# A change to a kernel

A Trainium2 kernel in raw Bass. Each change is traced through the code before it is run; then its result is given, and at the end why.

## The inputs

From the reference program:

~~~python
kernel_name = 'mk_gnn_preln_d2_gnn_r32_da72ae'
_drawn_inputs = setup_inputs
def setup_inputs(seed: int=0):
    np.random.seed(seed)
    _w = jnp.asarray
    def _rec_inputs():
        import jax
        import jax.numpy as jnp
        _gk = jax.random.key(seed)
        x = -0.0002928 + 1 * jax.random.normal(jax.random.fold_in(_gk, 1), (256, 512), jnp.float32)
        src = jax.random.randint(jax.random.fold_in(_gk, 2), (8192,), 0, 256, jnp.int32)
        dst = jax.random.randint(jax.random.fold_in(_gk, 3), (8192,), 0, 256, jnp.int32)
        _o = jnp.argsort(dst, stable=True)
        src = src[_o]
        dst = dst[_o]
        return (x, src, dst)
    x, src, dst = _rec_inputs()
    def _L0_gnn_setup():
        import jax, jax.numpy as jnp
        import numpy as np
        N = 256
        D = 512
        E = 8192
        STEPS = 3
        key = jax.random.key(seed)
        k1, k2, k3 = jax.random.split(key, 3)
        x = jax.random.normal(k1, (N, D), dtype=jnp.float32)
        edge_index = jax.random.randint(k2, (2, E), 0, N, dtype=jnp.int32)
        W = jax.random.normal(k3, (D, D), dtype=jnp.float32) / np.sqrt(D)
        b = jnp.zeros((D,), dtype=jnp.float32)
        diffusion_weights = jnp.ones((STEPS + 1,), dtype=jnp.float32) / (STEPS + 1)
        return {'x': x, 'edge_index': edge_index, 'W': W, 'b': b, 'diffusion_weights': diffusion_weights}
    _L0_gnn_all = _L0_gnn_setup()
    _L0_gnn_in = {k: v for k, v in _L0_gnn_all.items() if k in ('W', 'b', 'diffusion_weights')}
    del _L0_gnn_all
    def _L1_gnn_setup():
        import jax, jax.numpy as jnp
        import numpy as np
        NUM_NODES = 256
        NUM_EDGES = 8192
        IN_C = 512
        OUT_C = 512
        key = jax.random.key(seed)
        k1, k2, k3, k4 = jax.random.split(key, 4)
        x = jax.random.normal(k1, (NUM_NODES, IN_C), dtype=jnp.float32)
        edge_index = jax.random.randint(k2, (2, NUM_EDGES), 0, NUM_NODES, dtype=jnp.int64)
        W = jax.random.normal(k3, (OUT_C, IN_C), dtype=jnp.float32) * (1.0 / np.sqrt(IN_C))
        b = jax.random.normal(k4, (OUT_C,), dtype=jnp.float32) * 0.01
        return {'x': x, 'edge_index': edge_index, 'W': W, 'b': b}
    _L1_gnn_all = _L1_gnn_setup()
    _L1_gnn_in = {k: v for k, v in _L1_gnn_all.items() if k in ('W', 'b')}
    del _L1_gnn_all
    return {'x': x, 'src': src, 'dst': dst, 'L0_gnn_W': _L0_gnn_in['W'], 'L0_gnn_b': _L0_gnn_in['b'], 'L0_gnn_diffusion_weights': _L0_gnn_in['diffusion_weights'], 'L1_gnn_W': _L1_gnn_in['W'], 'L1_gnn_b': _L1_gnn_in['b']}
def setup_inputs(seed=0):
    import zlib
    import numpy as np
    out = dict(_drawn_inputs(seed))
    spreads = {'L0_gnn_b': (0.0, 0.1), 'L0_gnn_diffusion_weights': (0.25, 0.6)}
    factors = {'L1_gnn_b': 6.683}
    for name, (base, spread) in spreads.items():
        noise = np.random.default_rng([zlib.crc32(name.encode()), seed]).standard_normal(out[name].shape)
        drawn = base * np.exp(spread * noise) if base else spread * noise
        out[name] = jnp.asarray(drawn.astype(out[name].dtype))
    for name, factor in factors.items():
        out[name] = (out[name] * factor).astype(out[name].dtype)
    return out
~~~

## The kernel

This version passes the check below.

~~~python
from contextlib import ExitStack
import concourse.bass as bass
from concourse import mybir
F32 = mybir.dt.float32
BF16 = mybir.dt.bfloat16
FP16 = mybir.dt.float16
FP8 = mybir.dt.float8e5
I32 = mybir.dt.int32
U16 = mybir.dt.uint16
ALU = mybir.AluOpType
ACT = mybir.ActivationFunctionType
P = 128
EPS = 1e-5
def gnn_kernel(nc: bass.Bass, x, src, dst, w0, b0, dw, w1, b1, out):
    N, D = x.shape
    E = src.shape[0]
    NB = N // P
    DB = D // P
    CH = E // P
    SIZES = [CH // 8] * 7 + [CH // 16] * 2
    BATCHES = [slice(sum(SIZES[:b]), sum(SIZES[:b + 1])) for b in range(len(SIZES))]
    NBATCH = len(BATCHES)
    GROUP_OF = [0, 0, 0, 1, 1, 1, 2, 2, 2]
    NG = GROUP_OF[-1] + 1
    FOLD = 4096.0
    ONE8, FOLD8 = 60.0, 108.0
    ROUND = 1.5 * 2.0 ** 23 * FOLD
    assert NB == 2 and NG == 3 and len(GROUP_OF) == NBATCH
    edges = [P * sum(n for n, group in zip(SIZES, GROUP_OF) if group == g) for g in range(NG)]
    assert sum(SIZES) == CH and max(edges) < FOLD and edges[-1] <= FOLD / 2
    HALF = D // 2
    WARMUP = 36
    SCALE = 256.0
    SA, SB = 8, 16
    TA, TB = 8, 8
    with ExitStack() as ctx:
        def sb(name, shape, dt):
            return ctx.enter_context(nc.sbuf_tensor(name, shape, dt))
        def sem(name):
            return ctx.enter_context(nc.semaphore(name))
        bank = [ctx.enter_context(nc.psum_tensor(f"bank{i}", [P, 512], F32)) for i in range(8)]
        count_ps = [bank[0], bank[1], bank[2]]
        h0T_ps = [bank[2], bank[3]]
        h_ps = [bank[4], bank[5]]
        sym_ps = [bank[6], bank[7]]
        m2_ps = [bank[6], bank[7]]
        m3_ps = [bank[0], bank[1]]
        small_ps = bank[7]
        z_ps = [bank[6], bank[4], bank[0], bank[1]]
        w1T_ps = [bank[2], bank[3], bank[0], bank[1]]
        g_ps = [bank[4], bank[5], bank[6], bank[7]]
        PIECES = [(0, slice(0, D // 2), bank[2]), (0, slice(D // 2, D), bank[3]), (1, slice(0, D // 2), bank[4]),
                  (1, slice(D // 2, D - P), bank[5]), (1, slice(D - P, D), bank[6])]
        idx = sb("idx", [P, 2, CH], I32)
        x_sb = sb("x_sb", [P, NB, D], F32)
        w0_sb = sb("w0_sb", [P, DB, D], F32)
        w1_sb = sb("w1_sb", [P, DB, D], F32)
        b0_row = sb("b0_row", [P, D], F32)
        b1_row = sb("b1_row", [P, D], F32)
        dw_sb = sb("dw_sb", [P, 4], F32)
        iota_lo = sb("iota_lo", [P, SB], U16)
        iota_hi = sb("iota_hi", [P, SA, 2], U16)
        ident = sb("ident", [P, P], F32)
        ident_bf = sb("ident_bf", [P, P], BF16)
        eye = sb("eye", [P, NB, N], BF16)
        ones = sb("ones", [P, 1], BF16)
        eps = sb("eps", [P, 1], F32)
        field = sb("field", [P, 4, CH, 2], U16)
        parity = sb("parity", [P, 2, CH, 2], U16)
        upper = sb("upper", [P, CH, 2], BF16)
        byte_s = sb("byte_s", [P, CH, 2], BF16)
        shift_d = sb("shift_d", [P, CH, 2], BF16)
        byte_d = sb("byte_d", [P, CH, 2], BF16)
        hi_s = sb("hi_s", [P, CH, SA, 2], BF16)
        lo_s = sb("lo_s", [P, CH, SB], BF16)
        lov_s = sb("lov_s", [P, CH, SB], BF16)
        hi_d = sb("hi_d", [P, CH, TA, 2], BF16)
        lo_d = sb("lo_d", [P, CH, TB], BF16)
        lov_d = sb("lov_d", [P, CH, TB], BF16)
        hot_s = sb("hot_s", [P, CH, N // 2], U16)
        hot_d = sb("hot_d", [P, CH, P // 2], U16)
        rounded = sb("rounded", [P, NG, N], F32)
        seen = sb("seen", [P, NG, NB, N], BF16)
        prior = sb("prior", [P, NB, N], BF16)
        own = seen[:, NG - 1]
        prior_eye = sb("prior_eye", [P, NB, N], BF16)
        total = sb("total", [P, NB, N], BF16)
        absent = sb("absent", [P, NB, N], BF16)
        loop = sb("loop", [P, NB, N], BF16)
        adj = sb("adj", [P, NB, N], BF16)
        rowsum = sb("rowsum", [P, NB], F32)
        deg256 = sb("deg256", [P, NB], F32)
        e256 = sb("e256", [P, NB], F32)
        e_hi = sb("e_hi", [P, NB], FP16)
        e_lo = sb("e_lo", [P, NB], F32)
        einv = sb("einv", [P, NB], F32)
        ea = sb("ea", [P, 2, NB, N], FP16)
        em = sb("em", [P, 2, NB, N], FP16)
        w0deg = sb("w0deg", [P, NB], F32)
        dws = sb("dws", [P, 2], F32)
        diag_w0 = sb("diag_w0", [P, NB, P], F32)
        adj_w1 = sb("adj_w1", [P, NB, N], F32)
        poly_b = sb("poly_b", [P, NB, N], F32)
        poly = sb("poly", [P, NB, N], F32)
        deg = sb("deg", [P, NB], F32)
        droot = sb("droot", [P, NB], F32)
        dinv = sb("dinv", [P, NB], F32)
        dpart = sb("dpart", [P, 3, NB], BF16)
        drest = sb("drest", [P, 2, NB], F32)
        rowsq = sb("rowsq", [P, NB], F32)
        dscale = sb("dscale", [P, NB], F32)
        dscaled = sb("dscaled", [P, NB], F32)
        dbias = sb("dbias", [P, NB], F32)
        igain = sb("igain", [P, NB], F32)
        dout = sb("dout", [P, NB], F32)
        beta = sb("beta", [P, NB], F32)
        scratch = sb("scratch", [P, 5, D], F32)
        negmean = sb("negmean", [P, 2, NB], F32)
        sumsq = sb("sumsq", [P, 2, NB], F32)
        std = sb("std", [P, NB], F32)
        rstd = sb("rstd", [P, NB], F32)
        usum = sb("usum", [P, 2], F32)
        stat1_sb = sb("stat1_sb", [P, 2, 6], F32)
        mv = sb("mv", [P, 2], F32)
        gain = sb("gain", [P, NB], F32)
        h0 = sb("h0", [P, NB, D], F32)
        h0T = sb("h0T", [P, NB, DB, P], F32)
        w1T = sb("w1T", [P, DB, D], F32)
        hw = sb("hw", [P, NB, D], F32)
        xd = sb("xd", [P, NB, D], F32)
        u = sb("u", [P, NB, D], F32)
        centred = sb("centred", [P, NB, D], F32)
        h1 = sb("h1", [P, 2, NB, D], FP16)
        gT = sb("gT", [P, DB, N], F32)
        x1 = sb("x1", [P, NB, D], F32)
        rest = sb("rest", [P, NB, D], F32)
        o_sb = sb("o_sb", [P, NB, D], F32)
        src_in, dst_in, dw_in, b0_in, b1_in = (sem(n) for n in ("src_in", "dst_in", "dw_in", "b0_in", "b1_in"))
        x_in = [sem(f"x_in{m}") for m in range(NB)]
        w0_in = [sem(f"w0_in{k}") for k in range(3)]
        w1_in = sem("w1_in")
        iota_ok, ident_ok, eye_ok, const_ok = (sem(n) for n in ("iota_ok", "ident_ok", "eye_ok", "const_ok"))
        zero_ok, identb_ok = sem("zero_ok"), sem("identb_ok")
        fields_ok, bytes_ok, halves_ok, lov_ok = (sem(n) for n in ("fields_ok", "bytes_ok", "halves_ok", "lov_ok"))
        parity_ok, act_bytes = sem("parity_ok"), sem("act_bytes")
        hot_ok = sem("hot_ok")
        counted, rounded_ok, seen_low, seen_high, prior_ok = (
            sem(n) for n in ("counted", "rounded_ok", "seen_low", "seen_high", "prior_ok"))
        negmean0, sumsq0, std0, rstd0, h0_ok = (sem(n) for n in ("negmean0", "sumsq0", "std0", "rstd0", "h0_ok"))
        h0T_done, h0T_ok, w1T_done, w1T_act, w1T_dve = (
            sem(n) for n in ("h0T_done", "h0T_ok", "w1T_done", "w1T_act", "w1T_dve"))
        hw_done, hw_ok = sem("hw_done"), sem("hw_ok")
        sym_done, adj_ok, deg256_ok, e256_ok, ehi_ok, elo_ok = (
            sem(n) for n in ("sym_done", "adj_ok", "deg256_ok", "e256_ok", "ehi_ok", "elo_ok"))
        eahi_act = sem("eahi_act")
        prior_eye_ok, total_ok, absent_ok, loop_ok = (
            sem(n) for n in ("prior_eye_ok", "total_ok", "absent_ok", "loop_ok"))
        eahi_ok, ealo_ok, einv_ok, m2_done, emhi_ok, emlo_ok, m3_done = (
            sem(n) for n in ("eahi_ok", "ealo_ok", "einv_ok", "m2_done", "emhi_ok", "emlo_ok", "m3_done"))
        diag_ok, adjw_ok, polya_ok, polyb_ok, poly_ok, w0deg_ok, dws_ok, xd_ok = (
            sem(n) for n in ("diag_ok", "adjw_ok", "polya_ok", "polyb_ok", "poly_ok", "w0deg_ok", "dws_ok", "xd_ok"))
        deg_done, deg_ok, droot_ok, dinv_ok, dpart_ok, beta_done, beta_ok, dscale_ok, rowsq_ok, dbias_ok, dout_ok = (
            sem(n) for n in ("deg_done", "deg_ok", "droot_ok", "dinv_ok", "dpart_ok", "beta_done", "beta_ok",
                             "dscale_ok", "rowsq_ok", "dbias_ok", "dout_ok"))
        z_done, u_ok, negmean1, sumsq1, stat1, mv1, igain_ok, gain_ok = (
            sem(n) for n in ("z_done", "u_ok", "negmean1", "sumsq1", "stat1", "mv1", "igain_ok", "gain_ok"))
        centred_act, centred_dve = sem("centred_act"), sem("centred_dve")
        h1hi_ok, h1lo_ok, g_done, gT_act, gT_dve = (sem(n) for n in ("h1hi_ok", "h1lo_ok", "g_done", "gT_act", "gT_dve"))
        x1_ok, rest_ok, o_done, o_ok, stored = (sem(n) for n in ("x1_ok", "rest_ok", "o_done", "o_ok", "stored"))
        block = ctx.enter_context(nc.Block())
        @block.sync
        def _(sp):
            sp.dma_start(idx[:, 0, :], src.rearrange("(p c) -> p c", p=P)).then_inc(src_in, 16)
            for m in range(NB):
                sp.dma_start(x_sb[:, m, :], x[m * P:(m + 1) * P, :]).then_inc(x_in[m], 16)
            w0_v = w0.rearrange("(k p) n -> p k n", p=P)
            for i, blocks in enumerate((slice(0, 1), slice(1, 2), slice(2, DB))):
                sp.dma_start(w0_sb[:, blocks], w0_v[:, blocks]).then_inc(w0_in[i], 16)
            sp.dma_start(b0_row[:], b0.rearrange("(a d) -> a d", a=1).broadcast_to([P, D])).then_inc(b0_in, 16)
            sp.dma_start(w1_sb[:], w1.rearrange("(k p) n -> p k n", p=P)).then_inc(w1_in, 16)
            sp.dma_start(b1_row[:], b1.rearrange("(a d) -> a d", a=1).broadcast_to([P, D])).then_inc(b1_in, 16)
            for i, (m, cols, _) in enumerate(PIECES):
                sp.wait_ge(o_ok, i + 1)
                sp.dma_start(out[m * P:(m + 1) * P, cols], o_sb[:, m, cols]).then_inc(stored, 16)
            sp.wait_ge(stored, 16 * len(PIECES))
        @block.gpsimd
        def _(pool):
            pool.memset(ident_bf[:], 0.0).then_inc(zero_ok, 1)
            pool.wait_ge(zero_ok, 1)
            pool.affine_select(ident_bf[:], ident_bf[:], pattern=[[1, P]], compare_op=ALU.not_equal, fill=1.0,
                               base=0, channel_multiplier=-1).then_inc(identb_ok, 1)
            pool.iota(iota_lo[:], [[1, SB]], base=0, channel_multiplier=0,
                      allow_small_or_imprecise_dtypes=True).then_inc(iota_ok, 1)
            pool.iota(iota_hi[:], [[1, SA], [0, 2]], base=0, channel_multiplier=0,
                      allow_small_or_imprecise_dtypes=True).then_inc(iota_ok, 1)
            pool.memset(ident[:], 0.0).then_inc(zero_ok, 1)
            pool.memset(eye[:], 0.0).then_inc(zero_ok, 1)
            pool.memset(ones[:], 1.0).then_inc(const_ok, 1)
            pool.memset(eps[:], EPS).then_inc(const_ok, 1)
            pool.wait_ge(zero_ok, 3)
            pool.affine_select(ident[:], ident[:], pattern=[[1, P]], compare_op=ALU.not_equal, fill=1.0,
                               base=0, channel_multiplier=-1).then_inc(ident_ok, 1)
            pool.affine_select(eye[:], eye[:], pattern=[[-P, NB], [1, N]], compare_op=ALU.not_equal, fill=1.0,
                               base=0, channel_multiplier=-1).then_inc(eye_ok, 1)
            pool.wait_ge(eye_ok, 1)
            pool.wait_ge(prior_ok, 1)
            pool.tensor_tensor(prior_eye[:], prior[:], eye[:], ALU.add).then_inc(prior_eye_ok, 1)
            pool.wait_ge(prior_eye_ok, 1)
            pool.wait_ge(seen_low, NG)
            pool.wait_ge(seen_high, NG)
            pool.tensor_tensor(total[:], own, prior_eye[:], ALU.add).then_inc(total_ok, 1)
            for m in range(NB):
                pool.wait_ge(adjw_ok, m + 1)
                pool.wait_ge(diag_ok, m + 1)
                own_cols = adj_w1[:, m, m * P:(m + 1) * P]
                pool.tensor_tensor(own_cols, own_cols, diag_w0[:, m], ALU.add).then_inc(polya_ok, 1)
            pool.tensor_tensor(rowsq[:], rowsum[:], rowsum[:], ALU.mult).then_inc(rowsq_ok, 1)
            pool.wait_ge(deg_ok, 1)
            pool.tensor_scalar(dscale[:], deg[:], SCALE ** -2, None, ALU.mult).then_inc(dscale_ok, 1)
            pool.wait_ge(rowsq_ok, 1)
            pool.wait_ge(dscale_ok, 1)
            pool.tensor_scalar(dscaled[:], dscale[:], 1.0 / D, None, ALU.mult)
            pool.tensor_tensor(dbias[:], rowsq[:], dscale[:], ALU.mult).then_inc(dbias_ok, 1)
            pool.wait_ge(dbias_ok, 1)
            pool.tensor_scalar(dbias[:], dbias[:], EPS, None, ALU.mult).then_inc(dbias_ok, 1)
            pool.wait_ge(dinv_ok, 1)
            pool.tensor_copy(dpart[:, 0], dinv[:]).then_inc(dpart_ok, 1)
            pool.tensor_scalar(dout[:], dinv[:], 1.0 / SCALE, None, ALU.mult).then_inc(dout_ok, 1)
            pool.wait_ge(dpart_ok, 1)
            pool.tensor_tensor(drest[:, 0], dinv[:], dpart[:, 0], ALU.subtract).then_inc(dpart_ok, 1)
            pool.wait_ge(dpart_ok, 2)
            pool.tensor_copy(dpart[:, 1], drest[:, 0]).then_inc(dpart_ok, 1)
            pool.wait_ge(dpart_ok, 3)
            pool.tensor_tensor(dpart[:, 2], drest[:, 0], dpart[:, 1], ALU.subtract).then_inc(dpart_ok, 1)
        @block.scalar
        def _(act):
            act.dma_start(idx[:, 1, :], dst.rearrange("(p c) -> p c", p=P)).then_inc(dst_in, 16)
            act.dma_start(dw_sb[:], dw.rearrange("(a d) -> a d", a=1).broadcast_to([P, 4])).then_inc(dw_in, 16)
            act.preload_act_table(ACT.Sqrt)
            act.wait_ge(parity_ok, 1)
            act.activation(shift_d[:], parity[:, 1], ACT.Copy, scale=255.0, bias=1.0).then_inc(act_bytes, 1)
            act.activation(byte_s[:], parity[:, 0], ACT.Copy, scale=255.0 * ONE8, bias=ONE8).then_inc(act_bytes, 1)
            def centre0(m):
                act.wait_ge(x_in[m], 16)
                act.activation(scratch[:, m], x_sb[:, m], ACT.Copy, scale=-1.0 / D,
                               accum_out=negmean[:, 0, m:m + 1]).then_inc(negmean0, 1)
                act.wait_ge(negmean0, m + 1)
                for c in range(2):
                    half = slice(c * HALF, (c + 1) * HALF)
                    act.activation(h0[:, m, half], x_sb[:, m, half], ACT.Relu,
                                   bias=negmean[:, 0, m:m + 1]).then_inc(h0_ok, 1)
            def deviation0(m):
                act.activation(scratch[:, NB + m], x_sb[:, m], ACT.Square, bias=negmean[:, 0, m:m + 1],
                               accum_out=sumsq[:, 0, m:m + 1]).then_inc(sumsq0, 1)
            def take_h0(m):
                for c in range(2):
                    act.wait_ge(h0T_done, 2 * m + c + 1)
                    act.activation(h0T[:, m, 2 * c:2 * c + 2].rearrange("p k n -> p (k n)"), h0T_ps[c][:, 0:2 * P],
                                   ACT.Copy).then_inc(h0T_ok, 1)
            centre0(0)
            take_h0(0)
            centre0(1)
            for m in range(NB):
                deviation0(m)
            act.wait_ge(sumsq0, NB)
            act.wait_ge(const_ok, 2)
            act.activation(std[:], sumsq[:, 0], ACT.Sqrt, scale=1.0 / D, bias=eps[:, 0:1]).then_inc(std0, 1)
            take_h0(1)
            def take_w1(k):
                act.wait_ge(w1T_done, k + 1)
                act.activation(w1T[:, k], w1T_ps[k][:, :], ACT.Copy).then_inc(w1T_act, 1)
            for g in range(NG):
                if g < NG - 1:
                    act.wait_ge(counted, g + 1)
                    act.activation(rounded[:, g], count_ps[g][:, 0:N], ACT.Copy, bias=ROUND).then_inc(rounded_ok, 1)
                act.wait_ge(rounded_ok, g + 1)
                act.activation(seen[:, g, 1], rounded[:, g], ACT.Copy, bias=-ROUND).then_inc(seen_high, 1)
            act.wait_ge(dw_in, 16)
            act.wait_ge(adj_ok, 1)
            act.activation(adj_w1[:, 0], adj[:, 0], ACT.Copy, scale=dw_sb[:, 1:2]).then_inc(adjw_ok, 1)
            act.wait_ge(adj_ok, NB)
            act.activation(w0deg[:], rowsum[:], ACT.Copy, scale=dw_sb[:, 0:1]).then_inc(w0deg_ok, 1)
            act.wait_ge(e256_ok, 1)
            act.activation(ea[:, 0, 1], adj[:, 1], ACT.Copy, scale=e256[:, 1:2]).then_inc(eahi_act, 1)
            act.activation(adj_w1[:, 1], adj[:, 1], ACT.Copy, scale=dw_sb[:, 1:2]).then_inc(adjw_ok, 1)
            def diagonal(m):
                act.activation(diag_w0[:, m], eye[:, m, m * P:(m + 1) * P], ACT.Copy,
                               scale=w0deg[:, m:m + 1]).then_inc(diag_ok, 1)
            act.wait_ge(eye_ok, 1)
            act.wait_ge(w0deg_ok, 1)
            diagonal(0)
            for m in range(NB):
                act.wait_ge(m2_done, m + 1)
                act.wait_ge(einv_ok, 1)
                act.activation(em[:, 0, m], m2_ps[m][:, 0:N], ACT.Copy, scale=einv[:, m:m + 1]).then_inc(emhi_ok, 1)
            diagonal(1)
            act.wait_ge(total_ok, 1)
            act.activation(absent[:], total[:], ACT.Relu, scale=-1.0, bias=1.0).then_inc(absent_ok, 1)
            act.wait_ge(absent_ok, 1)
            act.activation(loop[:], absent[:], ACT.Copy, scale=-1.0, bias=1.0).then_inc(loop_ok, 1)
            act.wait_ge(deg_ok, 1)
            act.activation(droot[:], deg[:], ACT.Sqrt).then_inc(droot_ok, 1)
            for m in range(NB):
                act.activation(xd[:, m], x_sb[:, m], ACT.Copy, scale=rowsum[:, m:m + 1]).then_inc(xd_ok, 1)
            def value(m, c):
                half = slice(c * HALF, (c + 1) * HALF)
                act.wait_ge(gain_ok, m + 1)
                if (m, c) == (0, 1):
                    act.wait_ge(centred_act, 1)
                else:
                    act.wait_ge(centred_dve, m + c + 1)
                act.activation(h1[:, 0, m, half], centred[:, m, half], ACT.Copy,
                               scale=gain[:, m:m + 1]).then_inc(h1hi_ok, 1)
            act.wait_ge(negmean1, 1)
            act.activation(scratch[:, 2 * NB], u[:, 0], ACT.Square, bias=negmean[:, 1, 0:1],
                           accum_out=sumsq[:, 1, 0:1]).then_inc(sumsq1, 1)
            act.wait_ge(dbias_ok, 2)
            act.wait_ge(sumsq1, 1)
            act.activation(igain[:, 0:1], sumsq[:, 1, 0:1], ACT.Sqrt, scale=dscaled[:, 0:1],
                           bias=dbias[:, 0:1]).then_inc(igain_ok, 1)
            act.activation(centred[:, 0, HALF:D], u[:, 0, HALF:D], ACT.Relu,
                           bias=negmean[:, 1, 0:1]).then_inc(centred_act, 1)
            value(0, 0)
            act.wait_ge(mv1, 1)
            act.activation(igain[:, 1:2], mv[:, 1:2], ACT.Sqrt, scale=dscale[:, 1:2],
                           bias=dbias[:, 1:2]).then_inc(igain_ok, 1)
            value(0, 1)
            value(1, 0)
            value(1, 1)
            def take_g(c):
                act.wait_ge(g_done, c + 1)
                act.activation(gT[:, c], g_ps[c][:, 0:N], ACT.Copy).then_inc(gT_act, 1)
            take_w1(0)
            take_g(0)
            take_w1(1)
            take_w1(2)
            take_g(2)
            for m in range(NB):
                act.activation(x1[:, m], u[:, m], ACT.Copy, scale=einv[:, m:m + 1]).then_inc(x1_ok, 1)
        @block.vector
        def _(dve):
            halves = idx[:].bitcast(U16).rearrange("p s (c t) -> p s c t", t=2)
            def low_half(s):
                return halves[:, s, :, 0:1].broadcast_to([P, CH, 2])
            def field_of(f, s, shift_by, mask):
                return dve.tensor_scalar(field[:, f], low_half(s), shift_by, mask,
                                         ALU.logical_shift_right, ALU.bitwise_and)
            def paired(ap, n):
                return ap.rearrange("p c (a t) -> p c a t", a=1).broadcast_to([P, CH, n, 2])
            def shared(ap, n):
                return ap.rearrange("p (c n) t -> p c n t", c=1).broadcast_to([P, CH, n, 2])
            def in_pairs(ap):
                return ap.rearrange("p c (n t) -> p c n t", t=2)
            dve.wait_ge(src_in, 16)
            dve.tensor_scalar(parity[:, 0], low_half(0), 1, None, ALU.bitwise_and)
            field_of(0, 0, 5, SA - 1)
            field_of(1, 0, 1, SB - 1)
            dve.wait_ge(dst_in, 16)
            dve.tensor_scalar(parity[:, 1], low_half(1), 1, None, ALU.bitwise_and).then_inc(parity_ok, 1)
            field_of(2, 1, 4, TA - 1)
            field_of(3, 1, 1, TB - 1)
            dve.tensor_scalar(upper[:], low_half(1), float(P), FOLD8 - ONE8, ALU.is_ge, ALU.mult).then_inc(fields_ok, 1)
            dve.wait_ge(fields_ok, 1)
            dve.wait_ge(iota_ok, 2)
            lo_table = iota_lo[:].rearrange("p (n t) -> p n t", t=2)
            dve.tensor_tensor(in_pairs(lo_d[:]), shared(lo_table[:, 0:TB // 2], TB // 2),
                              paired(field[:, 3], TB // 2), ALU.is_equal)
            dve.tensor_tensor(in_pairs(lo_s[:]), shared(lo_table, SB // 2),
                              paired(field[:, 1], SB // 2), ALU.is_equal).then_inc(halves_ok, 1)
            dve.wait_ge(act_bytes, 1)
            dve.scalar_tensor_tensor(byte_d[:], upper[:], ONE8, shift_d[:], ALU.add, ALU.mult).then_inc(bytes_ok, 1)
            dve.tensor_tensor(hi_d[:], shared(iota_hi[:], TA), paired(field[:, 2], TA), ALU.is_equal)
            dve.tensor_tensor(hi_s[:], shared(iota_hi[:], SA), paired(field[:, 0], SA), ALU.is_equal)
            dve.wait_ge(halves_ok, 1)
            dve.wait_ge(bytes_ok, 1)
            dve.tensor_tensor(in_pairs(lov_d[:]), in_pairs(lo_d[:]), paired(byte_d[:], TB // 2), ALU.mult)
            dve.wait_ge(act_bytes, 2)
            dve.tensor_tensor(in_pairs(lov_s[:]), in_pairs(lo_s[:]), paired(byte_s[:], SB // 2),
                              ALU.mult).then_inc(lov_ok, 1)
            def expand(hot, hi, lov, na, nb, b):
                c, n = BATCHES[b], SIZES[b]
                o = hot[:, c].rearrange("p c (a n t) -> p c a n t", a=na, t=2)
                i0 = hi[:, c].rearrange("p c a (n t) -> p c a n t", n=1).broadcast_to([P, n, na, nb // 2, 2])
                i1 = lov[:, c].rearrange("p c (a n t) -> p c a n t", a=1, t=2).broadcast_to([P, n, na, nb // 2, 2])
                return dve.tensor_tensor(o, i0, i1, ALU.mult)
            def batch(b):
                expand(hot_d, hi_d, lov_d, TA, TB, b)
                expand(hot_s, hi_s, lov_s, SA, SB, b).then_inc(hot_ok, 1)
            def decode_low(g):
                dve.wait_ge(rounded_ok, g + 1)
                dve.scalar_tensor_tensor(seen[:, g, 0], rounded[:, g], ROUND, count_ps[g][:, 0:N], ALU.subtract,
                                         ALU.not_equal).then_inc(seen_low, 1)
            def take_hw(m):
                dve.wait_ge(b0_in, 16)
                dve.wait_ge(rstd0, 1)
                dve.wait_ge(hw_done, m + 1)
                dve.scalar_tensor_tensor(hw[:, m], h_ps[m][:, :], rstd[:, m:m + 1], b0_row[:], ALU.mult,
                                         ALU.add).then_inc(hw_ok, 1)
            dve.wait_ge(lov_ok, 1)
            for b in range(NBATCH):
                batch(b)
            for g in range(NG - 1):
                decode_low(g)
            dve.wait_ge(seen_low, NG - 1)
            dve.wait_ge(seen_high, NG - 1)
            dve.tensor_tensor(prior[:], seen[:, 0], seen[:, 1], ALU.max).then_inc(prior_ok, 1)
            dve.wait_ge(counted, NG)
            dve.tensor_scalar(rounded[:, NG - 1], count_ps[NG - 1][:, 0:N], ROUND, None, ALU.add).then_inc(rounded_ok, 1)
            decode_low(NG - 1)
            dve.wait_ge(std0, 1)
            dve.reciprocal(rstd[:], std[:]).then_inc(rstd0, 1)
            dve.wait_ge(eye_ok, 1)
            for m in range(NB):
                dve.wait_ge(sym_done, m + 1)
                dve.scalar_tensor_tensor(adj[:, m], sym_ps[m][:, 0:N], 1.0, eye[:, m], ALU.min, ALU.add,
                                         accum_out=rowsum[:, m:m + 1]).then_inc(adj_ok, 1)
            dve.wait_ge(adj_ok, NB)
            dve.tensor_scalar(deg256[:], rowsum[:], 1.0, 1.0 / SCALE, ALU.max, ALU.mult).then_inc(deg256_ok, 1)
            dve.wait_ge(deg256_ok, 1)
            dve.reciprocal(e256[:], deg256[:]).then_inc(e256_ok, 1)
            dve.wait_ge(e256_ok, 1)
            dve.tensor_copy(e_hi[:], e256[:]).then_inc(ehi_ok, 1)
            dve.tensor_scalar(ea[:, 0, 0], adj[:, 0], e256[:, 0:1], None, ALU.mult).then_inc(eahi_ok, 1)
            dve.wait_ge(ehi_ok, 1)
            dve.tensor_tensor(e_lo[:], e256[:], e_hi[:], ALU.subtract).then_inc(elo_ok, 1)
            dve.wait_ge(elo_ok, 1)
            for m in range(NB):
                dve.tensor_scalar(ea[:, 1, m], adj[:, m], e_lo[:, m:m + 1], None, ALU.mult).then_inc(ealo_ok, 1)
            dve.tensor_scalar(einv[:], e256[:], 1.0 / SCALE, None, ALU.mult).then_inc(einv_ok, 1)
            dve.wait_ge(dw_in, 16)
            dve.tensor_scalar(dws[:], dw_sb[:, 2:4], 1.0 / SCALE, None, ALU.mult).then_inc(dws_ok, 1)
            take_hw(0)
            for m in range(NB):
                dve.wait_ge(emhi_ok, m + 1)
                dve.wait_ge(einv_ok, 1)
                dve.scalar_tensor_tensor(em[:, 1, m], m2_ps[m][:, 0:N], einv[:, m:m + 1], em[:, 0, m], ALU.mult,
                                         ALU.subtract).then_inc(emlo_ok, 1)
            dve.wait_ge(dws_ok, 1)
            for m in range(NB):
                dve.wait_ge(polya_ok, m + 1)
                dve.scalar_tensor_tensor(poly_b[:, m], m2_ps[m][:, 0:N], dws[:, 0:1], adj_w1[:, m], ALU.mult,
                                         ALU.add).then_inc(polyb_ok, 1)
            for m in range(NB):
                dve.wait_ge(m3_done, m + 1)
                dve.wait_ge(polyb_ok, m + 1)
                dve.scalar_tensor_tensor(poly[:, m], m3_ps[m][:, 0:N], dws[:, 1:2], poly_b[:, m], ALU.mult,
                                         ALU.add).then_inc(poly_ok, 1)
            dve.wait_ge(deg_done, 1)
            dve.tensor_scalar(deg[:], small_ps[:, 0:NB], 1e-30, None, ALU.max).then_inc(deg_ok, 1)
            take_hw(1)
            dve.wait_ge(droot_ok, 1)
            dve.reciprocal(dinv[:], droot[:]).then_inc(dinv_ok, 1)
            def norm_gain1(m):
                dve.wait_ge(igain_ok, m + 1)
                dve.reciprocal(gain[:, m:m + 1], igain[:, m:m + 1]).then_inc(gain_ok, 1)
            def centre(c):
                cols = slice(c * HALF, (c + 1) * HALF)
                dve.wait_ge(mv1, 1)
                dve.tensor_scalar(centred[:, 1, cols], u[:, 1, cols], mv[:, 0:1], 0.0, ALU.subtract,
                                  ALU.max).then_inc(centred_dve, 1)
            def remainder(m, c):
                cols = slice(c * HALF, (c + 1) * HALF)
                dve.wait_ge(gain_ok, m + 1)
                if (m, c) == (0, 1):
                    dve.wait_ge(centred_act, 1)
                else:
                    dve.wait_ge(centred_dve, m + c + 1)
                dve.wait_ge(h1hi_ok, 2 * m + c + 1)
                dve.scalar_tensor_tensor(h1[:, 1, m, cols], centred[:, m, cols], gain[:, m:m + 1], h1[:, 0, m, cols],
                                         ALU.mult, ALU.subtract).then_inc(h1lo_ok, 1)
            def join(m, c):
                cols = slice(c * HALF, (c + 1) * HALF)
                dve.wait_ge(xd_ok, m + 1)
                dve.wait_ge(z_done, 2 * m + c + 1)
                dve.scalar_tensor_tensor(u[:, m, cols], z_ps[2 * m + c][:, 0:HALF], 0.0, xd[:, m, cols], ALU.max,
                                         ALU.add, accum_out=usum[:, c:c + 1] if m == 0 else None).then_inc(u_ok, 1)
            def stats(c):
                cols = slice(c * HALF, (c + 1) * HALF)
                dve.wait_ge(u_ok, 2 + c + 1)
                dve.bn_stats(stat1_sb[:, c], u[:, 1, cols]).then_inc(stat1, 1)
            join(0, 0)
            join(0, 1)
            dve.wait_ge(u_ok, 2)
            dve.tensor_scalar(negmean[:, 1, 0:1], usum[:, 0:1], usum[:, 1:2], -1.0 / D, ALU.add,
                              ALU.mult).then_inc(negmean1, 1)
            join(1, 0)
            dve.wait_ge(negmean1, 1)
            dve.tensor_scalar(centred[:, 0, 0:HALF], u[:, 0, 0:HALF], negmean[:, 1, 0:1], 0.0, ALU.add,
                              ALU.max).then_inc(centred_dve, 1)
            stats(0)
            join(1, 1)
            norm_gain1(0)
            stats(1)
            dve.wait_ge(beta_done, 1)
            dve.tensor_tensor(beta[:], small_ps[:, 16:16 + NB], dinv[:], ALU.mult).then_inc(beta_ok, 1)
            dve.wait_ge(stat1, 2)
            dve.bn_aggr(mv[:], stat1_sb[:]).then_inc(mv1, 1)
            centre(0)
            centre(1)
            norm_gain1(1)
            remainder(0, 0)
            remainder(0, 1)
            remainder(1, 0)
            remainder(1, 1)
            for c in (1, 3):
                dve.wait_ge(g_done, c + 1)
                dve.tensor_copy(gT[:, c], g_ps[c][:, 0:N]).then_inc(gT_dve, 1)
            dve.wait_ge(w1T_done, 4)
            dve.tensor_copy(w1T[:, 3], w1T_ps[3][:, :]).then_inc(w1T_dve, 1)
            dve.wait_ge(b1_in, 16)
            dve.wait_ge(beta_ok, 1)
            dve.wait_ge(dout_ok, 1)
            for m in range(NB):
                dve.wait_ge(x1_ok, m + 1)
                dve.scalar_tensor_tensor(rest[:, m], b1_row[:], beta[:, m:m + 1], x1[:, m], ALU.mult,
                                         ALU.add).then_inc(rest_ok, 1)
            for i, (m, cols, ps) in enumerate(PIECES):
                dve.wait_ge(rest_ok, m + 1)
                dve.wait_ge(o_done, i + 1)
                dve.scalar_tensor_tensor(o_sb[:, m, cols], ps[:, 0:cols.stop - cols.start], dout[:, m:m + 1],
                                         rest[:, m, cols], ALU.mult, ALU.add).then_inc(o_ok, 1)
        @block.tensor
        def _(pe):
            def cols(m):
                return slice(m * P, (m + 1) * P)
            hot_s8 = hot_s[:].bitcast(FP8)
            hot_d8 = hot_d[:].bitcast(FP8)
            pe.wait_ge(identb_ok, 1)
            for _ in range(WARMUP):
                pe.matmul(sym_ps[0][:, 0:P], ident_bf[:], ident_bf[:], start=True, stop=True)
            def turn_h0(m):
                for c in range(2):
                    pe.wait_ge(h0_ok, 2 * m + c + 1)
                    if m > 0:
                        pe.wait_ge(h0T_ok, 2 * (m - 1) + c + 1)
                    for k in range(2):
                        last = pe.transpose(h0T_ps[c][:, cols(k)], h0[:, m, cols(2 * c + k)], ident[:])
                    last.then_inc(h0T_done, 1)
            def turn_w1(k):
                pe.wait_ge(w1_in, 16)
                if k < 2:
                    pe.wait_ge(h0T_ok, 2 + k + 1)
                else:
                    pe.wait_ge(u_ok, k + 1)
                for o in range(DB):
                    last = pe.transpose(w1T_ps[k][:, cols(o)], w1_sb[:, o, cols(k)], ident[:])
                last.then_inc(w1T_done, 1)
            def times_w0(m, k, columns=(slice(0, D),)):
                if k % 2 == 0:
                    pe.wait_ge(h0T_ok, 2 * m + k // 2 + 1)
                pe.wait_ge(w0_in[min(k, 2)], 16)
                for n in columns:
                    mm = pe.matmul(h_ps[m][:, n], h0T[:, m, k], w0_sb[:, k, n], start=(k == 0), stop=(k == DB - 1))
                if k == DB - 1:
                    mm.then_inc(hw_done, 1)
            def count(b):
                g = GROUP_OF[b]
                first, final = b == GROUP_OF.index(g), b == NBATCH - 1 - GROUP_OF[::-1].index(g)
                pe.wait_ge(hot_ok, b + 1)
                if g == NG - 1:
                    pe.wait_ge(h0T_ok, 3)
                chunks = range(BATCHES[b].start, BATCHES[b].stop)
                for c in chunks:
                    mm = pe.matmul(count_ps[g][:, 0:N], hot_d8[:, c, :], hot_s8[:, c, :],
                                   start=(first and c == chunks[0]), stop=(final and c == chunks[-1]))
                if final:
                    mm.then_inc(counted, 1)
            pe.wait_ge(ident_ok, 1)
            turn_h0(0)
            times_w0(0, 0)
            times_w0(0, 1)
            count(0)
            turn_h0(1)
            count(1)
            count(2)
            for b in range(3, 6):
                count(b)
            for b in range(6, NBATCH):
                count(b)
            def add_both(m, of, first, final):
                pe.matmul(sym_ps[m][:, 0:N], ident_bf[:], of[:, m], start=first, stop=False)
                for k in range(NB):
                    last = pe.matmul(sym_ps[m][:, cols(k)], of[:, k, cols(m)], ident_bf[:],
                                     start=False, stop=(final and k == NB - 1))
                return last
            times_w0(0, 2)
            pe.wait_ge(prior_ok, 1)
            for m in range(NB):
                add_both(m, prior, True, False)
            pe.wait_ge(seen_low, NG)
            pe.wait_ge(seen_high, NG)
            for m in range(NB):
                add_both(m, own, False, True).then_inc(sym_done, 1)
            times_w0(0, 3)
            times_w0(1, 0)
            pe.wait_ge(adj_ok, NB)
            for m in range(NB):
                for part, ready in ((0, eahi_ok), (1, ealo_ok)):
                    for k in range(NB):
                        if part == 0 and k == 1:
                            pe.wait_ge(eahi_act, 1)
                        else:
                            pe.wait_ge(ready, k + 1)
                        mm = pe.matmul(m2_ps[m][:, 0:N], adj[:, k, cols(m)], ea[:, part, k],
                                       start=(part == 0 and k == 0), stop=(part == 1 and k == NB - 1))
                mm.then_inc(m2_done, 1)
            times_w0(1, 1)
            for m in range(NB):
                for k in range(NB):
                    pe.wait_ge(emhi_ok, k + 1)
                    pe.matmul(m3_ps[m][:, 0:N], adj[:, k, cols(m)], em[:, 0, k], start=(k == 0), stop=False)
                    pe.wait_ge(emlo_ok, k + 1)
                    mm = pe.matmul(m3_ps[m][:, 0:N], adj[:, k, cols(m)], em[:, 1, k], start=False, stop=(k == NB - 1))
                mm.then_inc(m3_done, 1)
            times_w0(1, 2)
            pe.wait_ge(loop_ok, 1)
            pe.wait_ge(const_ok, 1)
            pe.wait_ge(polyb_ok, NB)
            for m in range(NB):
                for k in range(NB):
                    mm = pe.matmul(small_ps[:, m:m + 1], loop[:, k, cols(m)], ones[:], start=(k == 0), stop=(k == NB - 1))
            mm.then_inc(deg_done, 1)
            times_w0(1, 3)
            def diffuse(part, k):
                m, c = part // 2, part % 2
                pe.wait_ge(poly_ok, k + 1)
                pe.wait_ge(hw_ok, k + 1)
                mm = pe.matmul(z_ps[part][:, 0:HALF], poly[:, k, cols(m)], hw[:, k, c * HALF:(c + 1) * HALF],
                               start=(k == 0), stop=(k == NB - 1))
                if k == NB - 1:
                    mm.then_inc(z_done, 1)
            for part, k in ((0, 0), (1, 0), (2, 0), (0, 1), (1, 1), (2, 1), (3, 0), (3, 1)):
                diffuse(part, k)
            pe.wait_ge(dpart_ok, 4)
            for m in range(NB):
                for t in range(3):
                    for k in range(NB):
                        mm = pe.matmul(small_ps[:, 16 + m:17 + m], loop[:, k, cols(m)], dpart[:, t, k:k + 1],
                                       start=(t == 0 and k == 0), stop=(t == 2 and k == NB - 1))
            mm.then_inc(beta_done, 1)
            turn_w1(0)
            turn_w1(1)
            turn_w1(2)
            turn_w1(3)
            def gather(k):
                for c in range(DB):
                    for part, ready in ((0, h1hi_ok), (1, h1lo_ok)):
                        if c % 2 == 0:
                            pe.wait_ge(ready, 2 * k + c // 2 + 1)
                        mm = pe.matmul(g_ps[c][:, 0:N], h1[:, part, k, cols(c)], loop[:, k],
                                       start=(k == 0 and part == 0), stop=(k == NB - 1 and part == 1))
                    if k == NB - 1:
                        mm.then_inc(g_done, 1)
            pe.wait_ge(beta_ok, 1)
            gather(0)
            gather(1)
            def times_w1(i, k):
                m, n, ps = PIECES[i]
                mm = pe.matmul(ps[:, 0:n.stop - n.start], gT[:, k, cols(m)], w1T[:, k, n],
                               start=(k == 0), stop=(k == DB - 1))
                if k == DB - 1:
                    mm.then_inc(o_done, 1)
            for k in range(DB):
                pe.wait_ge((gT_act, gT_dve)[k % 2], k // 2 + 1)
                if k < 3:
                    pe.wait_ge(w1T_act, k + 1)
                else:
                    pe.wait_ge(w1T_dve, 1)
                for i in range(2):
                    if (k, i) == (0, 1):
                        pe.wait_ge(w1T_act, 2)
                    times_w1(i, k)
            for i in range(2, len(PIECES)):
                for k in range(DB):
                    times_w1(i, k)
_INS = ["x", "src", "dst", "L0_gnn_W", "L0_gnn_b", "L0_gnn_diffusion_weights", "L1_gnn_W", "L1_gnn_b"]
def kernel(**inputs):
    import numpy as _np
    import concourse.bacc as _bacc
    from concourse import mybir as _mybir
    from concourse.bass_utils import run_bass_kernel_spmd as _run
    nc = _bacc.Bacc("TRN2", target_bir_lowering=False, num_devices=1)
    arrays, args = {}, []
    for name in _INS:
        a = _np.ascontiguousarray(inputs[name])
        arrays[f"in_{name}_dram"] = a
        args.append(nc.dram_tensor(f"in_{name}_dram", a.shape, _mybir.dt.from_np(a.dtype), kind="ExternalInput").ap())
    out = nc.dram_tensor("out_0_dram", arrays["in_x_dram"].shape, _mybir.dt.float32, kind="ExternalOutput").ap()
    gnn_kernel(nc, *args, out)
    r = _run(nc, [arrays], core_ids=[0])
    return r.results[0]["out_0_dram"]
~~~

## The check

Each version is built for the chip and then run in the instruction-level simulator with its race detector on. The run must end, and the outputs must be finite and agree with the reference within bounds. A version can fail by a data race, a semaphore race, a deadlock, NaN or inf, wrong values, a read of memory that it has not written, or a refusal by the build. The simulator fills memory that was never written with NaN and refuses most reads of bytes that still belong to an earlier tile.

## Change 1, to the kernel above

~~~diff
--- before.py
+++ after.py
@@ -65,6 +65,7 @@
         eye = sb("eye", [P, NB, N], BF16)
         ones = sb("ones", [P, 1], BF16)
         eps = sb("eps", [P, 1], F32)
+        below_fold = sb("below_fold", [P, 1], F32)
         field = sb("field", [P, 4, CH, 2], U16)
         parity = sb("parity", [P, 2, CH, 2], U16)
         upper = sb("upper", [P, CH, 2], BF16)
@@ -106,7 +107,7 @@
         droot = sb("droot", [P, NB], F32)
         dinv = sb("dinv", [P, NB], F32)
         dpart = sb("dpart", [P, 3, NB], BF16)
-        drest = sb("drest", [P, 2, NB], F32)
+        drest = sb("drest", [P, NB], F32)
         rowsq = sb("rowsq", [P, NB], F32)
         dscale = sb("dscale", [P, NB], F32)
         dscaled = sb("dscaled", [P, NB], F32)
@@ -197,6 +198,7 @@
             pool.memset(eye[:], 0.0).then_inc(zero_ok, 1)
             pool.memset(ones[:], 1.0).then_inc(const_ok, 1)
             pool.memset(eps[:], EPS).then_inc(const_ok, 1)
+            pool.memset(below_fold[:], 1.0 - FOLD).then_inc(const_ok, 1)
             pool.wait_ge(zero_ok, 3)
             pool.affine_select(ident[:], ident[:], pattern=[[1, P]], compare_op=ALU.not_equal, fill=1.0,
                                base=0, channel_multiplier=-1).then_inc(ident_ok, 1)
@@ -227,11 +229,11 @@
             pool.tensor_copy(dpart[:, 0], dinv[:]).then_inc(dpart_ok, 1)
             pool.tensor_scalar(dout[:], dinv[:], 1.0 / SCALE, None, ALU.mult).then_inc(dout_ok, 1)
             pool.wait_ge(dpart_ok, 1)
-            pool.tensor_tensor(drest[:, 0], dinv[:], dpart[:, 0], ALU.subtract).then_inc(dpart_ok, 1)
+            pool.tensor_tensor(drest[:], dinv[:], dpart[:, 0], ALU.subtract).then_inc(dpart_ok, 1)
             pool.wait_ge(dpart_ok, 2)
-            pool.tensor_copy(dpart[:, 1], drest[:, 0]).then_inc(dpart_ok, 1)
+            pool.tensor_copy(dpart[:, 1], drest[:]).then_inc(dpart_ok, 1)
             pool.wait_ge(dpart_ok, 3)
-            pool.tensor_tensor(dpart[:, 2], drest[:, 0], dpart[:, 1], ALU.subtract).then_inc(dpart_ok, 1)
+            pool.tensor_tensor(dpart[:, 2], drest[:], dpart[:, 1], ALU.subtract).then_inc(dpart_ok, 1)
         @block.scalar
         def _(act):
             act.dma_start(idx[:, 1, :], dst.rearrange("(p c) -> p c", p=P)).then_inc(dst_in, 16)
@@ -263,18 +265,18 @@
             for m in range(NB):
                 deviation0(m)
             act.wait_ge(sumsq0, NB)
-            act.wait_ge(const_ok, 2)
+            act.wait_ge(const_ok, 3)
             act.activation(std[:], sumsq[:, 0], ACT.Sqrt, scale=1.0 / D, bias=eps[:, 0:1]).then_inc(std0, 1)
             take_h0(1)
             def take_w1(k):
                 act.wait_ge(w1T_done, k + 1)
                 act.activation(w1T[:, k], w1T_ps[k][:, :], ACT.Copy).then_inc(w1T_act, 1)
-            for g in range(NG):
-                if g < NG - 1:
-                    act.wait_ge(counted, g + 1)
-                    act.activation(rounded[:, g], count_ps[g][:, 0:N], ACT.Copy, bias=ROUND).then_inc(rounded_ok, 1)
-                act.wait_ge(rounded_ok, g + 1)
-                act.activation(seen[:, g, 1], rounded[:, g], ACT.Copy, bias=-ROUND).then_inc(seen_high, 1)
+            for g in range(NG - 1):
+                act.wait_ge(counted, g + 1)
+                act.activation(rounded[:, g], count_ps[g][:, 0:N], ACT.Copy, bias=ROUND).then_inc(rounded_ok, 1)
+                act.activation(seen[:, g, 1], count_ps[g][:, 0:N], ACT.Relu, bias=below_fold[:, 0:1]).then_inc(seen_high, 1)
+            act.wait_ge(rounded_ok, NG)
+            act.activation(seen[:, NG - 1, 1], rounded[:, NG - 1], ACT.Copy, bias=-ROUND).then_inc(seen_high, 1)
             act.wait_ge(dw_in, 16)
             act.wait_ge(adj_ok, 1)
             act.activation(adj_w1[:, 0], adj[:, 0], ACT.Copy, scale=dw_sb[:, 1:2]).then_inc(adjw_ok, 1)
@@ -545,12 +547,11 @@
                 for o in range(DB):
                     last = pe.transpose(w1T_ps[k][:, cols(o)], w1_sb[:, o, cols(k)], ident[:])
                 last.then_inc(w1T_done, 1)
-            def times_w0(m, k, columns=(slice(0, D),)):
+            def times_w0(m, k):
                 if k % 2 == 0:
                     pe.wait_ge(h0T_ok, 2 * m + k // 2 + 1)
                 pe.wait_ge(w0_in[min(k, 2)], 16)
-                for n in columns:
-                    mm = pe.matmul(h_ps[m][:, n], h0T[:, m, k], w0_sb[:, k, n], start=(k == 0), stop=(k == DB - 1))
+                mm = pe.matmul(h_ps[m][:, :], h0T[:, m, k], w0_sb[:, k], start=(k == 0), stop=(k == DB - 1))
                 if k == DB - 1:
                     mm.then_inc(hw_done, 1)
             def count(b):
@@ -571,11 +572,7 @@
             times_w0(0, 1)
             count(0)
             turn_h0(1)
-            count(1)
-            count(2)
-            for b in range(3, 6):
-                count(b)
-            for b in range(6, NBATCH):
+            for b in range(1, NBATCH):
                 count(b)
             def add_both(m, of, first, final):
                 pe.matmul(sym_ps[m][:, 0:N], ident_bf[:], of[:, m], start=first, stop=False)
~~~

### Trace

1. The diff, hunk by hunk.
- H1: new SBUF tensor `below_fold` [P,1] F32.
- H2: `drest` shrinks from [P,2,NB] to [P,NB].
- H3: GpSimd `memset(below_fold, 1.0 - FOLD)`, a third increment of `const_ok`.
- H4: the three `drest[:, 0]` operands become `drest[:]`; `dpart_ok` unchanged.
- H5: ScalarE waits `const_ok` 3 instead of 2. For g = 0, 1, `seen[:, g, 1]` is now Relu of `count_ps[g]` (bank 0, bank 1) with bias `below_fold`, and `act.wait_ge(rounded_ok, g + 1)` is gone for those g. Group 2 keeps the old form behind `rounded_ok` 3.
- H6: `times_w0` loses `columns`; one matmul into `h_ps[m][:, :]`.
- H7: `count(1)` to `count(8)` merged into one loop.

2. H1, H3 and the constant wait. `below_fold` holds -4095.0, written only by the memset. Its reader is the Relu on ScalarE, which stands after `act.wait_ge(const_ok, 3)`. Three memsets increment `const_ok` by 1 each (`ones`, `eps`, `below_fold`), so 3 is reachable and means all three landed; `eps` is covered too. TensorE's `pe.wait_ge(const_ok, 1)` for `ones`: can another increment meet it? It follows `pe.wait_ge(loop_ok, 1)`, and `loop_ok` comes from ScalarE after its wait for 3, so the semaphore already stands at its final value. `zero_ok` still counts three memsets. A [P,1] F32 SBUF bias with a PSUM input is a legal ACTIVATE form. `below_fold` itself is 4 bytes a partition, no sum needed.

3. H2, H4. `drest[:, 0]` of [P,2,2] had shape [128,2]; `drest[:]` has shape [128,2], matching `dinv[:]` and `dpart[:, t]`. Written at `dpart_ok` 1→2, read after waits 2 and 3. No other line names `drest`. Closed.

4. H6, H7. The default `columns` was the single `slice(0, D)`, so the old loop issued `matmul(h_ps[m][:, 0:512], h0T[:, m, k], w0_sb[:, k, 0:512])`; the new line is that instruction, 512 fp32 columns, one bank. The old order of counts was 1, 2, 3..5, 6..8, and `range(1, 9)` yields the same. The TensorE stream is unchanged.

5. H5, values. A cell of `count_ps[g]` is low + 4096·high: byte 60 is 1.0 in fp8e5 and byte 108 is 2^12. Edges per group: 128·24 = 3072, 3072, 128·16 = 2048; the assert bounds low below 4096. New form: high = 0 gives low − 4095 ≤ 3072 − 4095 < 0, so 0; high ≥ 1 gives at least 4096 − 4095 = 1. Example low 2, high 1: 4098 − 4095 = 3. Downstream, `prior` is a max, `adj` takes `min(sym, 1.0)`, and `absent` is Relu(1 − total); each needs only 0 against ≥ 1, and bf16 rounding keeps both. The arithmetic holds.

6. H5, the ScalarE loop by hand.
- g = 0: wait `counted` ≥ 1; A0 reads bank 0 columns 0:256, writes `rounded[:, 0]`, `rounded_ok` → 1; B0 reads bank 0 columns 0:256, writes `seen[:, 0, 1]`, `seen_high` → 1.
- g = 1: wait `counted` ≥ 2; A1 reads bank 1, `rounded_ok` → 2; B1 reads bank 1, `seen_high` → 2.
- then wait `rounded_ok` ≥ 3, Copy from `rounded[:, 2]`, `seen_high` → 3.
The removed wait guarded a read of `rounded[:, g]` that B no longer makes, so no read-after-write opens on ScalarE. B is ordered after the matmuls by the `counted` wait above it.

7. Is `rounded_ok` ≥ 3 unambiguous, and can anything stall? The third increment is VectorE's `tensor_scalar(rounded[:, NG - 1], ...)`, after `dve.wait_ge(seen_high, NG - 1)` and `decode_low(1)`, which waited for 2. The order 1, 2, 3 is forced. `seen_high` 1 and 2 need only `counted`, so VectorE's wait for 2 is met without a cycle; totals stay 3 for GpSimd and TensorE.

8. Who else touches banks 0 and 1 while B0 and B1 run? VectorE:
`dve.wait_ge(rounded_ok, g + 1)`
`dve.scalar_tensor_tensor(seen[:, g, 0], rounded[:, g], ROUND, count_ps[g][:, 0:N], ...)`
`decode_low(0)` reads bank 0, partitions 0..127, columns 0:256, released by `rounded_ok` ≥ 1, which fires when A0 completes. B0 is issued after A0 and signals only `seen_high`. In the passing code the second activation read SBUF `rounded`, so A0 was ScalarE's last access of the bank and `rounded_ok` kept the two engines apart. Now B0 is the last access.

9. Does any earlier VectorE wait place `decode_low(g)` after B_g? Before it VectorE waits on `src_in`, `dst_in`, `fields_ok`, `iota_ok`, `halves_ok`, `act_bytes` (1, 2), `bytes_ok`, `lov_ok`, then issues the nine batches with no wait. `act_bytes` comes from the first two ScalarE activations, long before B0. `dve.wait_ge(seen_high, NG - 1)` stands after both decodes. In the other direction B_g waits on `counted` only, never on `seen_low`. So B0 against `decode_low(0)` on bank 0, and B1 against `decode_low(1)` on bank 1, have no order either way.

10. Does read against read count? The Trainium skill, PSUM — Partial Sum Buffer, states that two engines on one bank and quadrant at once raise a collision error, that a ScalarE read with a VectorE read is included, and that colliding readers mostly get wrong data; guarding is by bank, not by address. Both reads span all four quadrants. For g = 0, VectorE may still be expanding batches when B0 runs, so the overlap in time depends on the schedule, though the missing order does not. For g = 1, `counted` 2 follows batch 5; if VectorE has finished batch 8 and is parked on `rounded_ok` ≥ 2, A1's completion releases `decode_low(1)` just as B1 starts on bank 1. This is an unordered bank conflict.

11. Later writers of these banks. `m3_ps` = bank 0, bank 1 are written after `pe.wait_ge(seen_high, NG)`, which follows B0 and B1, so the overwrite is ordered. Bank 2 is read only by VectorE for group 2, as before. TensorE's counts for groups 1 and 2 go to banks 1 and 2 while B0 reads bank 0, and group 2 writes bank 2 while B1 reads bank 1: different banks.

12. Weighing. H1 to H4, H6 and H7 close, the new decode is numerically sound, the semaphore totals agree and no wait is unreachable. One fault stands: ScalarE's new Relu reads of `count_ps[0]` and `count_ps[1]` and VectorE's `decode_low` reads of the same banks are unordered on every schedule, since `rounded_ok` now fires one instruction too early to guard the bank. The remaining doubt is whether the detector treats two reads as a conflict; the check lists bank conflicts among data races. The forecast is a data race, first on bank 0 at `decode_low(0)`.

Verdict before the run: it fails with a data race (chance of passing: 10 in 100).

### Result

The version failed with a data race.

~~~text
PsumBankConflict: PSUM bank conflict (core 0): DVE READ(bank0) and the earlier Activation READ(bank0) both use PSUM bank 0, partitions 0-31, and nothing orders them: the earlier instruction is Activation instruction #19 and engine DVE is only synchronized with Activation instructions through #18.
Prior Instruction I-157 : ACT Activation out=[dt.bfloat16@seen_set+256:[[1536, 128], [1, 256]]] in=[dt.float32@bank0_set:[[512, 128], [1, 256]], dt.float32@below_fold_set:[[1, 128], [1, 1]], 1, 0] func=ActivationFunctionType.Relu  update:S[seen_high]++1
Current Instruction I-265 : DVE TensorScalarPtr wait:S[rounded_ok]>=1 out=[dt.bfloat16@seen_set:[[1536, 128], [1, 256]]] in=[dt.float32@rounded_set:[[768, 128], [1, 256]], 51539607552, dt.float32@bank0_set:[[512, 128], [1, 256]]] op0=AluOpType.subtract reverse0=False op1=AluOpType.not_equal reverse1=False apply_transpose=False is_tensor_scalar_addr=False is_scalar_tensor_tensor=True is_tensor_tensor_scan=False negate_second_output=False  update:S[seen_low]++1
~~~

## Trying a fix

Steps 8 and 9 found this. Activation #19, I-157, is the new Relu that updates `seen_high`; DVE's I-265 is `decode_low(0)`, whose `rounded_ok` ≥ 1 reaches only #18, the Copy. The increment of `rounded_ok` must come from ScalarE's last read of each bank, for both groups.

~~~diff
--- before.py
+++ after.py
@@ -274,6 +274,6 @@
             for g in range(NG - 1):
                 act.wait_ge(counted, g + 1)
+                act.activation(seen[:, g, 1], count_ps[g][:, 0:N], ACT.Relu, bias=below_fold[:, 0:1]).then_inc(seen_high, 1)
                 act.activation(rounded[:, g], count_ps[g][:, 0:N], ACT.Copy, bias=ROUND).then_inc(rounded_ok, 1)
-                act.activation(seen[:, g, 1], count_ps[g][:, 0:N], ACT.Relu, bias=below_fold[:, 0:1]).then_inc(seen_high, 1)
             act.wait_ge(rounded_ok, NG)
             act.activation(seen[:, NG - 1, 1], rounded[:, NG - 1], ACT.Copy, bias=-ROUND).then_inc(seen_high, 1)
~~~

The Relu now stands before the Copy, and ScalarE runs in order, so `rounded_ok` at g + 1 puts both reads of bank g before `decode_low(g)`. Both activations still follow the `counted` wait. Neither reads the other's output, the totals stay 3, and no wait is added that could deadlock. The third `seen_high` increment still follows `rounded_ok` 3. What is left is a fault the first stop hid, perhaps in the Relu's values, but their arithmetic holds. Chance of passing: 93 in 100.

The patched version passed the check.

The run confirms that order between each Relu and its group's `decode_low` suffices in the simulator; the patched version was not run on a chip. The swap cures the fault, keeps the Relu decode and gives up only the unsafe overlap. "must come from ScalarE's last read of each bank" is false twice: a wait on `seen_high` in `decode_low` would also do, and `take_w1(2)` reads bank 0 later.

## Why change 1 failed

The deciding rule comes from the Trainium skill, PSUM — Partial Sum Buffer: two engines must not use one bank and quadrant at once, read against read included.

`decode_low` also stands in the passing kernel. There the second activation read SBUF `rounded[:, g]`, so `rounded_ok` covered ScalarE's only read of that group's counts.

On a chip (not run) an overlap in time would raise the collision error and likely return wrong reads, by that page; whether the overlap occurs depends on timing.

The trace in hindsight. Steps 8 to 10 decided it, with the right cause, pair and bank; the failing run reported bank 0 and not the same fault on bank 1. Step 8 overstates with "ScalarE's last access of the bank": `take_w1(2)` later reads `w1T_ps[2]`, which is `bank[0]`; the claim holds for the count phase, and the finding is unaffected. The numbers of step 5 recount: 3072, 3072 and 2048 edges, bias -4095.

The message settles the doubt of step 12: the detector counts two reads of one PSUM bank and quadrant by different engines as a conflict when nothing orders them. Step 12 is wrong that the check lists bank conflicts among data races: the check's text names data races but no bank conflicts, and only the result classes this bank conflict as a data race. The patched version keeps the Relu decode and the wait for `const_ok` 3, which supports steps 2 and 5 in the simulator.

To carry over. When a change moves an instruction's input from an SBUF copy to the PSUM bank itself, list every access by another engine to that bank in the same quadrants, reads included, and check that each is ordered before or after the new instruction, directly or through a chain of waits. Where the other access is to come later, a wait that reaches only the instruction before the new one does not give that order.
